# A change to a kernel

A Trainium2 kernel in Tile. Each change is traced through the code before it is run; then its result is given, and at the end why.

## The reference

~~~python
import numpy as np
import jax
import jax.numpy as jnp
def _softmax(x, axis=-1):
    return jax.nn.softmax(x, axis=axis)
def _gelu(x):
    return jax.nn.gelu(x, approximate=True)
def _silu(x):
    return jax.nn.silu(x)
def _sigmoid(x):
    return jax.nn.sigmoid(x)
def _layernorm(x, axis=-1, eps=1e-05):
    m = jnp.mean(x, axis=axis, keepdims=True)
    v = jnp.var(x, axis=axis, keepdims=True)
    return (x - m) / jnp.sqrt(v + eps)
def _scatter_add(tgt, idx, src, axis=0):
    return tgt.at[idx].add(src)
def _segment_sum(src, seg, n):
    return jax.ops.segment_sum(src, seg, n)
kernel_name = 'mk_adaln_ffn_d1_seqx_r4_4a0a41'
def setup_inputs(seed: int=0):
    np.random.seed(seed)
    _w = jnp.asarray
    def _rec_inputs():
        import jax
        import jax.numpy as jnp
        _rk = jax.random.key(seed)
        x = -7.109e-05 + 0.9999 * jax.random.normal(jax.random.fold_in(_rk, 1), (2, 1024, 256), jnp.float32)
        _lenS = 1024 - jax.random.randint(jax.random.fold_in(_rk, 7), (2,), 0, max(1, 1024 // 4) + 1, jnp.int32)
        _lenS2 = 1024 - jax.random.randint(jax.random.fold_in(_rk, 8), (2,), 0, max(1, 1024 // 4) + 1, jnp.int32)
        cond_1024 = 0.00191187 + 0.999416 * jax.random.normal(jax.random.fold_in(_rk, 11), (2, 256), jnp.float32)
        return (x, cond_1024)
    x, cond_1024 = _rec_inputs()
    def _L0_cond_setup():
        import jax, jax.numpy as jnp
        import numpy as np
        N, T, D, H = (64, 64, 256, 256)
        key = jax.random.key(seed)
        k1, k2, k3, k4 = jax.random.split(key, 4)
        x = jax.random.normal(k1, (N, T, D), dtype=jnp.float32)
        h0 = jax.random.normal(k2, (N, H), dtype=jnp.float32)
        Wx = jax.random.normal(k3, (D, H), dtype=jnp.float32) / jnp.sqrt(jnp.float32(D))
        Wh = jax.random.normal(k4, (H, H), dtype=jnp.float32) / jnp.sqrt(jnp.float32(H))
        b = jnp.zeros((H,), dtype=jnp.float32)
        return {'x': x, 'h0': h0, 'Wx': Wx, 'Wh': Wh, 'b': b}
    _L0_cond_all = _L0_cond_setup()
    _L0_cond_in = {k: v for k, v in _L0_cond_all.items() if k in ('Wx', 'Wh', 'b')}
    del _L0_cond_all
    def _L0_ffn_setup():
        import jax, jax.numpy as jnp
        import numpy as np
        B, S, H = (2, 512, 256)
        E, I, K = (8, 1024, 2)
        def _moe_forward(x, gate_w, wg, wu, wd):
            b, s, h = x.shape
            x_flat = x.reshape(-1, h)
            logits = x_flat @ gate_w.T
            top_v, top_i = jax.lax.top_k(logits, K)
            probs = jax.nn.softmax(top_v.astype(jnp.float32), axis=-1).astype(logits.dtype)
            one_hot = jax.nn.one_hot(top_i, E, dtype=probs.dtype)
            combine = jnp.einsum('tk,tke->et', probs, one_hot)
            def body(acc, ws):
                wge, wue, wde, we = ws
                hidden = jax.nn.silu(x_flat @ wge.T) * (x_flat @ wue.T)
                return (acc + we[:, None] * (hidden @ wde.T), None)
            out, _ = jax.lax.scan(body, jnp.zeros_like(x_flat), (wg, wu, wd, combine))
            return out.reshape(b, s, h)
        key = jax.random.key(seed)
        ks = jax.random.split(key, 5)
        scale_h = 1.0 / np.sqrt(H)
        scale_i = 1.0 / np.sqrt(I)
        x = jax.random.normal(ks[0], (B, S, H), dtype=jnp.float32)
        gate_w = jax.random.normal(ks[1], (E, H), dtype=jnp.float32) * scale_h
        wg = jax.random.normal(ks[2], (E, I, H), dtype=jnp.float32) * scale_h
        wu = jax.random.normal(ks[3], (E, I, H), dtype=jnp.float32) * scale_h
        wd = jax.random.normal(ks[4], (E, H, I), dtype=jnp.float32) * scale_i
        return {'x': x, 'gate_w': gate_w, 'wg': wg, 'wu': wu, 'wd': wd}
    _L0_ffn_all = _L0_ffn_setup()
    _L0_ffn_in = {k: v for k, v in _L0_ffn_all.items() if k in ('gate_w', 'wg', 'wu', 'wd')}
    del _L0_ffn_all
    return {'x': x, 'cond_1024': cond_1024, 'L0_cond_Wx': _L0_cond_in['Wx'], 'L0_cond_Wh': _L0_cond_in['Wh'], 'L0_cond_b': _L0_cond_in['b'], 'L0_ffn_gate_w': _L0_ffn_in['gate_w'], 'L0_ffn_wg': _L0_ffn_in['wg'], 'L0_ffn_wu': _L0_ffn_in['wu'], 'L0_ffn_wd': _L0_ffn_in['wd']}
def reference(x, cond_1024, L0_cond_Wx, L0_cond_Wh, L0_cond_b, L0_ffn_gate_w, L0_ffn_wg, L0_ffn_wu, L0_ffn_wd):
    import jax
    import jax.numpy as jnp
    def _L0_cond_ref(x, h0, Wx, Wh, b):
        import jax, jax.numpy as jnp
        import numpy as np
        N, T, D, H = (64, 64, 256, 256)
        xW = jnp.einsum('ntd,dh->nth', x, Wx) + b
        def step(prev_h, xw_t):
            next_h = jnp.tanh(xw_t + prev_h @ Wh)
            return (next_h, next_h)
        _, hs = jax.lax.scan(step, h0, jnp.swapaxes(xW, 0, 1))
        return jnp.swapaxes(hs, 0, 1)
    def _L0_ffn_ref(x, gate_w, wg, wu, wd):
        import jax, jax.numpy as jnp
        import numpy as np
        B, S, H = (2, 512, 256)
        E, I, K = (8, 1024, 2)
        def _moe_forward(x, gate_w, wg, wu, wd):
            b, s, h = x.shape
            x_flat = x.reshape(-1, h)
            logits = x_flat @ gate_w.T
            top_v, top_i = jax.lax.top_k(logits, K)
            probs = jax.nn.softmax(top_v.astype(jnp.float32), axis=-1).astype(logits.dtype)
            one_hot = jax.nn.one_hot(top_i, E, dtype=probs.dtype)
            combine = jnp.einsum('tk,tke->et', probs, one_hot)
            def body(acc, ws):
                wge, wue, wde, we = ws
                hidden = jax.nn.silu(x_flat @ wge.T) * (x_flat @ wue.T)
                return (acc + we[:, None] * (hidden @ wde.T), None)
            out, _ = jax.lax.scan(body, jnp.zeros_like(x_flat), (wg, wu, wd, combine))
            return out.reshape(b, s, h)
        return _moe_forward(x, gate_w, wg, wu, wd)
    x = x + _L0_ffn_ref(_L0_cond_ref(x, cond_1024, L0_cond_Wx, L0_cond_Wh, L0_cond_b), L0_ffn_gate_w, L0_ffn_wg, L0_ffn_wu, L0_ffn_wd)
    return x
_drawn_inputs = setup_inputs
def setup_inputs(seed=0):
    import zlib
    import numpy as np
    out = dict(_drawn_inputs(seed))
    spreads = {'L0_cond_b': (0.0, 0.1)}
    factors = {}
    for name, (base, spread) in spreads.items():
        noise = np.random.default_rng([zlib.crc32(name.encode()), seed]).standard_normal(out[name].shape)
        drawn = base * np.exp(spread * noise) if base else spread * noise
        out[name] = jnp.asarray(drawn.astype(out[name].dtype))
    for name, factor in factors.items():
        out[name] = (out[name] * factor).astype(out[name].dtype)
    return out
~~~

## The kernel

This version passes the check below.

~~~python
from contextlib import ExitStack
import concourse.bass as bass
import concourse.tile as tile
from concourse import mybir
from concourse.bass import ds
from concourse._compat import with_exitstack
F32 = mybir.dt.float32
F32R = mybir.dt.float32r
F16 = mybir.dt.float16
I32 = mybir.dt.int32
U32 = mybir.dt.uint32
AF = mybir.ActivationFunctionType
ALU = mybir.AluOpType
AX = mybir.AxisListType
PSUM = bass.MemoryType.PSUM
DRAM = bass.MemoryType.DRAM
P = 128
D = 256
NT = 2048
L = 16
R = 16
E = 8
FF = 1024
NIC = FF // P
SPE = NT // P
MT = 4
KO = 3
ROW = D + E
S0 = 8
S16 = 28
GRP = 4
NA = 8
ET = 2
PIECES = (4, 6, 8, 10, 12, 14)
TOL = 2.0**-18
SLOW = (0, 2)
class InOrder:
    def __init__(self, tc, engine):
        self.tc, self.engine = tc, engine
    def __getattr__(self, name):
        f = getattr(self.engine, name)
        return lambda *a, **k: self.tc.keep_in_program_order(f(*a, **k))
@with_exitstack
def rnn_moe(ctx, tc, xT, xrows, h0T, Wx, Wh, b, gw, W, out):
    nc = tc.nc
    pe = tc.keep_in_program_order
    vec, act, pool = (InOrder(tc, e) for e in (nc.vector, nc.scalar, nc.gpsimd))
    cst = ctx.enter_context(tc.tile_pool(name="cst", bufs=1))
    dram = ctx.enter_context(tc.tile_pool(name="dram", bufs=1, space=DRAM))
    ov = ctx.enter_context(tc.tile_pool(name="ov", bufs=1))
    wctx = ctx.enter_context(ExitStack())
    rows_d = dram.tile([NT, ROW], F32, name="rows_d")
    rows_e = dram.tile([NA * P, ROW], F32, name="rows_e")
    ig = cst.tile([P, 2, P + E], F32, name="ig")
    ident = cst.tile([P, P], F32, name="ident")
    iota_i = cst.tile([P, P], I32, name="iota_i")
    iota_f = cst.tile([P, P], F32, name="iota_f")
    part_i = cst.tile([P, R], I32, name="part_i")
    tokp1 = cst.tile([P, R], F32, name="tokp1")
    iota_m = cst.tile([P, P, 2 * GRP], F16, name="iota_m")
    tok16 = cst.tile([P, R, 2], F16, name="tok16")
    trash = cst.tile([P, E * SPE // MT, MT], F32, name="trash").rearrange("p a b -> p (a b)")
    trash_i = cst.tile([P, E * SPE // MT, MT], I32, name="trash_i")
    upper = cst.tile([P, P], F16, name="upper")
    ones16 = cst.tile([P, P], F16, name="ones16")
    base = cst.tile([P, E], F16, name="base")
    last = cst.tile([P, E, SPE - MT], F32, name="last")
    nc.gpsimd.iota(iota_i, pattern=[[1, P]], base=0, channel_multiplier=0)
    nc.gpsimd.iota(part_i, pattern=[[P, R]], base=1, channel_multiplier=1)
    nc.gpsimd.iota(trash_i, pattern=[[0, E * SPE // MT], [P, MT]], base=NT + 1, channel_multiplier=1)
    def constants(part):
        if part == 0:
            vec.tensor_copy(iota_f, iota_i)
            vec.tensor_copy(tokp1, part_i)
            vec.tensor_scalar(ident, iota_f, 1.0, tokp1[:, 0:1], ALU.add, ALU.is_equal)
        elif part == 1:
            vec.tensor_scalar(upper, iota_f, 1.0, tokp1[:, 0:1], ALU.add, ALU.is_gt)
            vec.tensor_copy(ig[:, 0, 0:P], ident)
            vec.tensor_copy(ig[:, 1, E : P + E], ident)
            vec.tensor_copy(iota_m, iota_f.unsqueeze(2).to_broadcast([P, P, 2 * GRP]))
        elif part == 2:
            vec.tensor_copy(tok16, tokp1.unsqueeze(2).to_broadcast([P, R, 2]))
            vec.tensor_copy(trash, trash_i.rearrange("p a b -> p (a b)"))
            vec.memset(ones16, 1.0)
            vec.tensor_scalar(base, iota_f[:, 0:E], float(SPE), None, ALU.mult)
        else:
            v = last.rearrange("p e t -> p (e t)")
            vec.tensor_scalar(v, iota_f[:, 0 : E * (SPE - MT)], float(P), float(MT * P), ALU.mult, ALU.add)
            vec.scalar_tensor_tensor(last, iota_f[:, 0:E].unsqueeze(2).to_broadcast([P, E, SPE - MT]), float(MT * P), last, ALU.mult, ALU.add)
    wpool = wctx.enter_context(tc.tile_pool(name="wpool", bufs=2))
    rawp = wctx.enter_context(tc.tile_pool(name="rawp", bufs=3))
    hidp = wctx.enter_context(tc.tile_pool(name="hidp", bufs=4))
    gp = wctx.enter_context(tc.tile_pool(name="gp", bufs=13))
    rt = wctx.enter_context(tc.tile_pool(name="rt", bufs=2))
    pgu = wctx.enter_context(tc.tile_pool(name="pgu", bufs=4, space=PSUM))
    ptp = wctx.enter_context(tc.tile_pool(name="ptp", bufs=2, space=PSUM))
    py = wctx.enter_context(tc.tile_pool(name="py", bufs=1, space=PSUM))
    def pgu_tile():
        return pgu.tile([P, 512], F32, name="pgu_t", tag="pgu")
    def ptr_tile():
        return ptp.tile([P, 512], F32, name="ptr", tag="ptr")
    def y_tile(i):
        return py.tile([P, 512], F32, name=f"yb{i}")
    def raw_tile():
        return rawp.tile([P, 2048], F32, name="raw", tag="raw")
    def split_tiles():
        t = {}
        for nm in ("gu_g", "gu_u"):
            t[nm] = [wpool.tile([P, 2, FF], F32R, name=f"{nm}{i}", tag=f"{nm}{i}") for i in range(2)]
        t["d"] = [wpool.tile([P, NIC, D], F32R, name=f"wd{i}", tag=f"wd{i}") for i in range(2)]
        return t
    def flat(t):
        return t.rearrange("p a c -> p (a c)")
    NAMES = ("gu_g", "gu_u", "d")
    def split_piece(t, raws, n, eng):
        c, o = n // 2, n % 2 * 1024
        hi, lo = (flat(v)[:, o : o + 1024] for v in t[NAMES[c]])
        raw = raws[c][:, o : o + 1024]
        pe(nc.scalar.copy(hi, raw))
        pe(eng.tensor_tensor(lo, raw, hi.bitcast(F32), ALU.subtract))
    inv = cst.tile([P, P], F32, name="inv")
    gidx = cst.tile([P, P], I32, name="gidx")
    sidx = cst.tile([P, P], I32, name="sidx")
    flags = cst.tile([P, 4], F32, name="flags")
    flags_i = cst.tile([P, 4], I32, name="flags_i")
    inv_e = cst.tile([P, ET], F32, name="inv_e")
    def gather_index(gi, v):
        vec.tensor_scalar(gi, v, -1.0, 0.0, ALU.add, ALU.max)
    def scatter_index(si, v, e_):
        vec.scalar_tensor_tensor(e_, v, 0.0, trash[:, 0 : v.shape[1]], ALU.is_equal, ALU.mult)
        vec.scalar_tensor_tensor(si, v, -1.0, e_, ALU.add, ALU.add)
    early = split_tiles()
    hall = [flat(t).bitcast(F32).rearrange("p (r c) -> p r c", r=R) for t in early["gu_g"]]
    xs = [flat(t).bitcast(F32) for t in early["gu_u"]]
    spare = [flat(t) for t in early["d"]]
    w_first = split_tiles()
    xp = wctx.enter_context(tc.tile_pool(name="xp", bufs=2))
    def token_parts(pool, n):
        return [pool.tile([P, 2, n * P], F32R, name=f"{nm}{n}") for nm in ("xhi", "xlo")]
    def transpose_tokens(x, tiles, which, ks, pt=None, engines=(nc.scalar, nc.vector)):
        n = len(ks) * len(which) * P
        pt = ptr_tile()[:, 0:n] if pt is None else pt[:, 0:n]
        pt = pt.rearrange("p (k i c) -> p k i c", k=len(ks), i=len(which))
        for m, k in enumerate(ks):
            for j, i in enumerate(which):
                pe(nc.tensor.transpose(pt[:, m, j, :], tiles[i][:, k * (P + E) : k * (P + E) + P], ident))
        c = slice(which[0] * P, (which[-1] + 1) * P)
        kk = slice(ks[0], ks[-1] + 1)
        pf = pt.rearrange("p k i c -> p k (i c)")
        hi, lo = (t[:, kk, c] for t in x)
        engines[0].copy(hi, pf)
        engines[1].tensor_tensor(lo, pf, hi.bitcast(F32), ALU.subtract)
    c1 = wctx.enter_context(ExitStack())
    rp = c1.enter_context(tc.tile_pool(name="rp", bufs=1))
    hp = c1.enter_context(tc.tile_pool(name="hp", bufs=3))
    rows2 = ov.tile([P, GRP * ROW], F32, name="rows2")
    wx = rp.tile([P, 2, D], F32, name="wx")
    wh = rp.tile([P, 2, D], F32, name="wh")
    bs = rp.tile([P, 2], F32, name="bs")
    h0 = rp.tile([P, 2, 2], F32, name="h0")
    zl = cst.tile([P, P], F32, name="zl")
    warm = rt.tile([P, 1], F32, name="warm")
    vec.memset(zl, 0.0)
    def load_x(eng, a, c):
        for k in range(2):
            eng.dma_start(xs[k][:, a:c], xT[k * P : (k + 1) * P, a:c])
    nc.sync.dma_start(wx, Wx.rearrange("(k p) h -> p k h", p=P))
    load_x(act, 1024, 1280)
    nc.sync.dma_start(bs, b.rearrange("(j p) -> p j", p=P))
    act.activation(warm, zl[:, 0:1], AF.Tanh)
    for c in range(4):
        constants(c)
    load_x(nc.sync, 1280, 1536)
    nc.sync.dma_start(h0, h0T.rearrange("(k p) b -> p k b", p=P))
    nc.sync.dma_start(wh, Wh.rearrange("(k p) h -> p k h", p=P))
    for a, c in ((1536, 2048), (0, 512), (512, 1024)):
        load_x(nc.sync, a, c)
    gwv = gw.rearrange("(k p) e -> p k e", p=P)
    nc.sync.dma_start(ig[:, 0, P : P + E], gwv[:, 0, :])
    nc.sync.dma_start(ig[:, 1, 0:E], gwv[:, 1, :])
    def start_output():
        nc.sync.dma_start(out[0:NT, :], xrows)
        nc.sync.dma_start(out[NT : NT + MT * P, :], xrows[0 : MT * P, :])
    wh16 = rp.tile([P, 2, D], F16, name="wh16")
    wxs = [rp.tile([P, 2, D], F32R, name=f"wx{i}") for i in range(2)]
    xparts = [
        [spare[0][:, o + i * 512 : o + (i + 1) * 512].rearrange("p (k t) -> p k t", k=2) for i in range(2)]
        for o in (0, 1024)
    ]
    xw = [
        hidp.tile([P, 512], F32R, name=nm, tag=nm).bitcast(F32).rearrange("p (j i t) -> p j i t", j=2, i=2)
        for nm in ("hh", "hl")
        for _ in range(4)
    ]
    acc = [[pgu_tile()[:, 0:P] for j in range(2)] for a in range(2)]
    pos_ps = y_tile(0)[:, 0 : (GRP + 1) * E].rearrange("p (i e) -> p i e", e=E)
    inv_ps = y_tile(1)[:, 0:P]
    def fl(t):
        return t.rearrange("p b q -> p (b q)")
    def bq(t):
        return t.rearrange("p (b q) -> p b q", b=2)
    for _ in range(2):
        for a in range(2):
            for j in range(2):
                pe(nc.tensor.matmul(acc[a][j], lhsT=zl, rhs=zl, start=True, stop=True, skip_group_check=True))
    order = [(S0 // 2 + m) % (R // 2) for m in range(R // 2)]
    def x_first(i):
        r = S0 + i
        pt = ptr_tile()[:, 0 : 2 * P].rearrange("p (j t) -> p j t", j=2)
        for j in range(2):
            for k in range(2):
                pe(nc.tensor.matmul(pt[:, j, :], lhsT=wx[:, k, j * P : (j + 1) * P], rhs=xs[k][:, r * P : (r + 1) * P], start=(k == 0), stop=(k == 1)))
        vec.tensor_tensor(xw[r // 2][:, :, i, :], pt, bs.unsqueeze(2).to_broadcast([P, 2, P]), ALU.add)
    def x_split(n, k, eng, low=pool):
        m = order[n]
        hi, lo = (t[:, k, :] for t in xparts[n % 2])
        x = xs[k][:, m * 2 * P : (m + 1) * 2 * P]
        (act.copy if eng is act else eng.tensor_copy)(hi, x)
        low.tensor_tensor(lo, x, hi.bitcast(F32), ALU.subtract)
    def x_product(n, j):
        m = order[n]
        pt = ptr_tile()[:, 0 : 2 * P]
        ops = [(wxs[a][:, k, j * P : (j + 1) * P], xparts[n % 2][c][:, k, :]) for k in range(2) for a, c in ((0, 0), (1, 0), (0, 1))]
        for i, (l, r) in enumerate(ops):
            pe(nc.tensor.matmul(pt, lhsT=l, rhs=r, start=(i == 0), stop=(i == len(ops) - 1)))
        return pt
    def x_store(n, j, pt):
        vec.tensor_scalar(xw[order[n]][:, j].rearrange("p i t -> p (i t)"), pt, bs[:, j : j + 1], None, ALU.add)
    def seed(s, fresh=None):
        sh = 3 - s // L
        r = s % L
        for j in range(2):
            to = bq(acc[s % 2][j])[:, :, sh:64]
            if j == 1 and fresh is not None:
                vec.tensor_scalar(to, bq(fresh[:, r % 2 * P : (r % 2 + 1) * P])[:, :, 0 : 64 - sh], bs[:, j : j + 1], None, ALU.add)
            else:
                copy = act.copy if j == 1 and s >= 50 else vec.tensor_copy
                copy(to, bq(xw[r // 2][:, j, r % 2, :])[:, :, 0 : 64 - sh])
    early_tiles, late_tiles = [], []
    NV = SPE - MT
    valid = ov.tile([P, E, NV], F32, name="valid")
    eq = ov.tile([P, P - ET], F32, name="eq")
    sel = ov.tile([P, R, E], F16, name="sel")
    hot_space = spare[1].bitcast(F16)
    groups = []
    for g in range(R // GRP):
        o = (g % 2) * 4 * GRP * P
        gr = {"r0": g * GRP, "n": GRP}
        space = rows2 if g == 2 else xs[g % 3 % 2][:, 0 : GRP * ROW]
        gr["rows"] = space.rearrange("p (i c) -> p i c", c=ROW)
        gr["am"], gr["bv"] = (hot_space[:, o + c * 2 * GRP * P : o + (c + 1) * 2 * GRP * P].rearrange("p (m i) -> p m i", m=P) for c in range(2))
        groups.append(gr)
    def route_tile(gr, r):
        i = r - gr["r0"]
        if i == 0:
            gr["mx"] = rt.tile([P, gr["n"], 8], F32, name="mx")
            gr["mi"] = rt.tile([P, gr["n"], 8], U32, name="mi")
        pt = ptr_tile()[:, 0:ROW]
        for k in range(2):
            pe(nc.tensor.matmul(pt[:, k * P : (k + 1) * P + E], lhsT=hall[k][:, r, :], rhs=ig[:, k, :], start=(k == 0), stop=(k == 1), skip_group_check=True))
        act.copy(gr["rows"][:, i, :], pt)
    def route_max(gr, r):
        i = r - gr["r0"]
        lg = gr["rows"][:, i, P : P + E]
        vec.max(gr["mx"][:, i, :], lg)
        vec.max_index(gr["mi"][:, i, :], gr["mx"][:, i, :], lg)
    def route_choice(gr):
        n = gr["n"]
        gr["oh"] = oh = rt.tile([P, n, 2, E], F32, name="oh")
        vec.tensor_tensor(
            oh,
            iota_f[:, 0:E].unsqueeze(1).unsqueeze(1).to_broadcast([P, n, 2, E]),
            gr["mi"][:, :, 0:2].unsqueeze(3).to_broadcast([P, n, 2, E]),
            ALU.is_equal,
        )
        vec.tensor_tensor(sel[:, gr["r0"] : gr["r0"] + n, :], oh[:, :, 0, :], oh[:, :, 1, :], ALU.add)
        gr["dl"] = dl = rt.tile([P, n], F32, name="dl")
        vec.tensor_tensor(dl, gr["mx"][:, :, 1], gr["mx"][:, :, 0], ALU.subtract)
    def rows_out(gr, cs):
        a, b = gr["r0"] * P, (gr["r0"] + gr["n"]) * P
        to = rows_e if b <= NA * P else rows_d
        for o, e in cs:
            nc.sync.dma_start(to[a:b, o:e].rearrange("(i p) c -> p i c", p=P), gr["rows"][:, :, o:e])
    def early_rows(g, eng):
        a, b = g * GRP * P, (g + 1) * GRP * P
        eng.dma_start(rows_d[a:b, :], rows_e[a:b, :])
    def route_exp(gr):
        gr["ex"] = rt.tile([P, gr["n"]], F32, name="ex")
        act.activation(gr["ex"], gr["dl"], AF.Exp)
    def route_position(gr):
        n, r0 = gr["n"], gr["r0"]
        w = n + 1
        ops = [(ones16, base.unsqueeze(1).to_broadcast([P, w, E]), pos_ps), (upper, sel[:, r0 : r0 + n, :], pos_ps[:, 0:n, :])]
        for r in range(r0 + n):
            m = max(0, r - r0 + 1)
            ops.append((ones16, sel[:, r : r + 1, :].to_broadcast([P, w - m, E]), pos_ps[:, m:w, :]))
        for m, (l, x, o) in enumerate(ops):
            pe(nc.tensor.matmul(
                o.rearrange("p i e -> p (i e)"), lhsT=l, rhs=x,
                start=(m == 0), stop=(m == len(ops) - 1), skip_group_check=True))
    def route_code(gr):
        n = gr["n"]
        rows = route_rows(gr)
        tmp = rt.tile([P, n, 2, E], F32, name="tmp")
        next(rows)
        vec.tensor_tensor(tmp, gr["oh"], pos_ps[:, 0:n, :].unsqueeze(2).to_broadcast([P, n, 2, E]), ALU.mult)
        code = rt.tile([P, n, 2], F32, name="code")
        next(rows)
        vec.tensor_reduce(code, tmp, AX.X, ALU.add)
        next(rows)
        big = 1.5 * 2.0**23 * P
        vv = rt.tile([P, n, 2], F32, name="vv")
        vec.tensor_scalar(vv, code, 0.5 - P / 2, big, ALU.add, ALU.add)
        gr["v16"] = v16 = rt.tile([P, n, 2], F16, name="v16")
        vec.tensor_scalar(v16, vv, -big, 1.0 / P, ALU.add, ALU.mult)
        gr["m16"] = m16 = rt.tile([P, n, 2], F16, name="m16")
        vec.scalar_tensor_tensor(m16, v16, -float(P), code, ALU.mult, ALU.add)
        if gr["r0"] + n == NA:
            vec.tensor_scalar(gap, pos_ps[:, n, 0:1], -1.0 / P, float(ET), ALU.mult, ALU.add)
            vec.tensor_scalar(base[:, 0:1], gap, 0.0, None, ALU.max)
    gap = ov.tile([P, 1], F32, name="gap")
    def route_onehot(gr, part):
        n, r0 = gr["n"], gr["r0"]
        sh = [P, P, 2 * n]
        def row(t):
            return t.rearrange("p i c -> p (i c)").unsqueeze(1).to_broadcast(sh)
        if part == 0:
            vec.tensor_tensor(gr["bv"], iota_m[:, :, 0 : 2 * n], row(gr["v16"]), ALU.is_equal)
        elif part == 1:
            eng = pool if gr["slow"] else vec
            eng.tensor_tensor(gr["bv"], gr["bv"], row(tok16[:, r0 : r0 + n, :]), ALU.mult)
        else:
            vec.tensor_tensor(gr["am"], iota_m[:, :, 0 : 2 * n], row(gr["m16"]), ALU.is_equal)
    def route_slots(gr, i):
        for c in range(2):
            first = gr["r0"] + i == 0 and c == 0
            last = gr["r0"] + i == R - 1 and c == 1
            pe(nc.tensor.matmul(inv_ps, lhsT=gr["am"][:, :, 2 * i + c], rhs=gr["bv"][:, :, 2 * i + c], start=first, stop=last, skip_group_check=True))
    def route_rows(gr):
        n, ex = gr["n"], gr["ex"]
        sm = rt.tile([P, n], F32, name="sm")
        vec.tensor_scalar(sm, ex, 1.0, None, ALU.add)
        yield
        pr = rt.tile([P, n, 2], F32, name="pr")
        vec.reciprocal(pr[:, :, 0], sm)
        yield
        vec.tensor_tensor(pr[:, :, 1], ex, pr[:, :, 0], ALU.mult)
        ohp = rt.tile([P, n, 2, E], F32, name="ohp")
        pool.tensor_tensor(ohp, gr["oh"], pr.unsqueeze(3).to_broadcast([P, n, 2, E]), ALU.mult)
        pool.tensor_tensor(gr["rows"][:, :, P : P + E], ohp[:, :, 0, :], ohp[:, :, 1, :], ALU.add)
        yield
    def gather(idx, rows=rows_d):
        xg = gp.tile([P, ROW], F32, name="xg")
        nc.gpsimd.indirect_dma_start(
            out=xg, out_offset=None, in_=rows[:, :],
            in_offset=bass.IndirectOffsetOnAxis(ap=idx, axis=0),
        )
        return xg
    def scatter(idx, y):
        return nc.gpsimd.indirect_dma_start(
            out=out[:, :], out_offset=bass.IndirectOffsetOnAxis(ap=idx, axis=0),
            in_=y, in_offset=None, compute_op=ALU.add,
        )
    def early_slots():
        vec.tensor_copy(inv_e, inv_ps[:, 0:ET])
        gather_index(gidx[:, 0:ET], inv_e)
        eq_e = rt.tile([P, ET], F32, name="eq_e")
        scatter_index(sidx[:, 0:ET], inv_e, eq_e)
        early_tiles.extend(gather(gidx[:, i : i + 1], rows_e) for i in range(ET))
    x4 = token_parts(xp, MT)
    def early_turn(i):
        transpose_tokens(x4, early_tiles, [i], [0, 1], pgu_tile(), (act, vec))
    def all_slots():
        gather_index(gidx[:, ET:P], inv_ps[:, ET:P])
        vec.tensor_copy(inv, inv_ps)
        late_tiles.extend(gather(gidx[:, i : i + 1]) for i in range(ET, MT))
        vec.tensor_tensor(valid, pos_ps[:, GRP, :].unsqueeze(2).to_broadcast([P, E, NV]), last, ALU.is_gt)
        scatter_index(sidx[:, ET:P], inv[:, ET:P], eq)
    first_raws = [{}, {}]
    def first_load(e, c):
        first_raws[e][c] = raw_tile()
        nc.sync.dma_start(first_raws[e][c], W[e][:, c * 2048 : (c + 1) * 2048])
    def first_weights(c, o):
        hi, lo = (flat(v) for v in w_first[NAMES[c]])
        raw = first_raws[0][c]
        cc = slice(o, o + 512)
        if c == 0:
            pool.tensor_copy(hi[:, cc], raw[:, cc])
        else:
            act.copy(hi[:, cc], raw[:, cc])
        (pool if c == 0 else vec).tensor_tensor(lo[:, cc], raw[:, cc], hi[:, cc].bitcast(F32), ALU.subtract)
    todo = {}
    def at(step, f, *args):
        todo.setdefault(step, []).append(lambda: f(*args))
    def run(step):
        for t in sorted(t for t in todo if t <= step):
            for f in todo.pop(t):
                f()
    for c in range(3):
        at(16 + c, first_load, 0, c)
        at(36 + 4 * c, first_load, 1, c)
        for o in range(4):
            at((22, 29, 37)[c] + 2 * o, first_weights, c, 512 * o)
    at(28, start_output)
    for g, gr in enumerate(groups):
        gr["slow"] = g in SLOW
        t0 = 48 + gr["r0"] + gr["n"]
        for r in range(gr["r0"], gr["r0"] + gr["n"]):
            at(r + 49, route_tile, gr, r)
            at(min(r + 50, 64), route_max, gr, r)
        if g == R // GRP - 1:
            at(64, route_choice, gr)
            at(64.1, route_exp, gr)
            at(64.1, act.activation, warm, zl[:, 0:1], AF.Silu)
            at(64, rows_out, gr, ((0, P), (P + E, ROW)))
            at(64.12, route_position, gr)
            at(64.12, route_code, gr)
            at(64.12, rows_out, gr, ((P, P + E),))
            at(64.15, route_onehot, gr, 0)
            at(64.15, route_onehot, gr, 1)
            at(64.3, route_onehot, gr, 2)
            for i in range(gr["n"]):
                at(66.6, route_slots, gr, i)
            continue
        at(t0 + 1, route_choice, gr)
        at(t0 + 1.5, route_exp, gr)
        at(t0 + 2, route_position, gr)
        at(t0 + 2, route_code, gr)
        at(t0 + 1.5, rows_out, gr, ((0, P), (P + E, ROW)))
        at(t0 + 2, rows_out, gr, ((P, P + E),))
        at(t0 + (3, 3, 4.05)[g], route_onehot, gr, 0)
        at(t0 + (3, 3, 4.05)[g], route_onehot, gr, 1)
        at((t0 + 4, t0 + 3, t0 + 4.15)[g], route_onehot, gr, 2)
        for i in range(gr["n"]):
            at(t0 + (5.5, 4.9, 6.6)[g], route_slots, gr, i)
    at(60.95, early_slots)
    at(63.9, early_turn, 0)
    at(64, early_turn, 1)
    at(56, early_rows, 0, nc.sync)
    at(64.9, early_rows, 1, act)
    at(66.6, all_slots)
    inj = {}
    for s, q in ((15, 2), (31, 1), (47, 0)):
        t = rp.tile([P, 2, 2, 64], F16 if s + 1 < S16 else F32, name=f"inj{s}")
        inj[s] = (t, q)
        if q:
            nc.gpsimd.memset(t[:, :, :, 0:q], 0.0)
        for k in range(2):
            nc.gpsimd.tensor_copy(t[:, k, :, q], h0[:, k, :])
    vec.tensor_copy(flat(wxs[0]), flat(wx))
    vec.tensor_tensor(flat(wxs[1]), flat(wx), flat(wxs[0]).bitcast(F32), ALU.subtract)
    for k in range(2):
        x_split(1, k, act, (vec, pool)[k])
    x_first(0)
    vec.tensor_copy(wh16, wh)
    x_first(1)
    seed(S0 + 1)
    x_store(1, 0, x_product(1, 0))
    prev = None
    for s in range(S0, 64):
        if s > S0:
            blocks = [(0, 0), (1, 0), (0, 1), (1, 1)] if s % 2 == 0 else [(0, 0), (0, 1), (1, 0), (1, 1)]
            w = wh16 if s < S16 else wh
            for i, (j, k) in enumerate(blocks):
                if i == 2:
                    run(s - 0.5)
                pe(nc.tensor.matmul(acc[s % 2][j], lhsT=w[:, k, j * P : (j + 1) * P], rhs=prev[k], start=False, stop=True, skip_group_check=True))
        n, late = (s - S0 + 3) // 2, None
        if n < R // 2:
            pt = x_product(n, (s - S0 + 3) % 2)
            if s % 2 == 0:
                late = n, 1, pt
            else:
                x_store(n, 0, pt)
        elif s < S16:
            pt = ptr_tile()[:, 0:P]
            for _ in range(2):
                pe(nc.tensor.matmul(pt, lhsT=zl, rhs=zl, start=True, stop=True))
        q0 = 0
        if s in inj:
            t, q = inj[s]
            q0 = q + 1
            dst = [t[:, k] for k in range(2)]
        elif s >= 48:
            dst = [bq(hall[k][:, s - 48, :]) for k in range(2)]
        else:
            half = s + 1 < S16
            t = hp.tile([P, 2, 2, 64], F16 if half else F32, name="h16" if half else "h32")
            dst = [t[:, k] for k in range(2)]
        if s == S0:
            q0 = 3 - s // L
            pool.memset(t[:, :, :, 0:q0], 0.0)
        for j in range(2):
            x = bq(xw[s // 2][:, j, s % 2, :])[:, :, 0 : 64 - q0] if s == S0 else bq(acc[s % 2][j])[:, :, q0:64]
            act.activation(dst[j][:, :, q0:64], x, AF.Tanh)
        prev = [fl(d) for d in dst]
        if s + 2 < 64:
            seed(s + 2, late and late[2])
        if late:
            x_store(*late)
        if s == S0:
            for k in range(2):
                x_split(2, k, act)
        n = (s - S0 + 6) // 2
        if n < R // 2:
            x_split(n, (s - S0) % 2, act)
        run(s)
    df = ov.tile([P, 2, 2, 63], F32, name="df")
    for k in range(2):
        vec.tensor_tensor(df[:, k], inj[47][0][:, k, :, 1:64], bq(hall[k][:, L - 1, :])[:, :, 0:63], ALU.subtract)
    c1.close()
    rank = ov.tile([P, E, NV], F32, name="rank")
    one = ov.tile([P, E, NV], F32, name="one")
    okm = ov.tile([P, 1], F32, name="okm")
    okh = ov.tile([P, 1], F16, name="okh")
    def starts_flag(ps):
        pe(nc.tensor.matmul(ps, lhsT=ones16, rhs=okh, start=True, stop=True))
        vec.tensor_scalar(flags[:, 0:1], ps, P - 0.5, None, ALU.is_lt)
    def starts_check():
        vec.tensor_tensor(df, df, df, ALU.mult)
        vec.tensor_scalar(df, df, TOL * TOL, None, ALU.is_le)
        vec.tensor_reduce(okm, df, AX.XYZ, ALU.min)
        vec.tensor_copy(okh, okm)
    def rank_tables():
        vec.memset(one, 1.0)
        vec.tensor_tensor_scan(flat(rank), flat(one), flat(valid), 0.0, ALU.mult, ALU.add)
        for c in range(2):
            vec.tensor_scalar(flags[:, 1 + c : 2 + c], rank[:, E - 1, NV - 1 : NV], -float(KO + c), 0.0, ALU.add, ALU.max)
        vec.tensor_tensor(flags[:, 3:4], flags[:, 0:1], flags[:, 1:2], ALU.add)
        vec.tensor_copy(flags_i, flags)
    def extra_tables(pool, kth, n):
        sh = [P, n, E, NV]
        bc = lambda t: t.unsqueeze(1).to_broadcast(sh)
        hit = pool.tile(sh, F32, name="hit")
        scr = pool.tile(sh, F32, name="scr")
        oinv = pool.tile([P, n], F32, name="oinv")
        oe = pool.tile([P, n], F32, name="oe")
        oeq = pool.tile([P, n], F32, name="oeq")
        oe_i = pool.tile([P, n], I32, name="oe_i")
        gi = pool.tile([P, n], I32, name="ogidx")
        si = pool.tile([P, n], I32, name="osidx")
        oh = pool.tile([P, n, E], F32, name="ooh")
        vec.tensor_tensor(hit, bc(rank), kth.unsqueeze(2).unsqueeze(2).to_broadcast(sh), ALU.is_equal)
        vec.tensor_tensor(hit, hit, bc(valid), ALU.mult)
        yield
        vec.tensor_tensor(scr, hit, bc(inv.rearrange("p (e j) -> p e j", e=E)[:, :, MT:SPE]), ALU.mult)
        vec.tensor_reduce(oinv, scr, AX.XY, ALU.add)
        yield
        vec.tensor_tensor(scr, hit, iota_f[:, 0:E].unsqueeze(1).unsqueeze(3).to_broadcast(sh), ALU.mult)
        vec.tensor_reduce(oe, scr, AX.XY, ALU.add)
        vec.tensor_copy(oe_i, oe)
        yield
        gather_index(gi, oinv)
        scatter_index(si, oinv, oeq)
        vec.tensor_tensor(oh, iota_f[:, 0:E].unsqueeze(1).to_broadcast([P, n, E]), oe.unsqueeze(2).to_broadcast([P, n, E]), ALU.is_equal)
        yield gi, si, oe_i, oh
    with ExitStack() as c2:
        yp = c2.enter_context(tc.tile_pool(name="yp", bufs=4))
        exp_ = c2.enter_context(tc.tile_pool(name="extra", bufs=2))
        def products(lhs_rhs, pt=None, terms=((0, 0), (1, 0), (0, 1)), first=True):
            if pt is None:
                pt = pgu_tile()
            for i, j in terms:
                for n, (a, b) in enumerate(lhs_rhs):
                    pe(nc.tensor.matmul(
                        pt, lhsT=a[i], rhs=b[j],
                        start=(first and i + j + n == 0), stop=(j == 1 and n == len(lhs_rhs) - 1), skip_group_check=True))
            return pt
        def gated(pg, pu):
            g = hidp.tile([P, 512], F32, name="g", bufs=2)[:, 0 : pg.shape[1]]
            nc.scalar.activation(g, pg, AF.Silu)
            nc.vector.tensor_tensor(g, g, pu, ALU.mult)
            return g
        def halves(src):
            n = src.shape[1]
            hh = hidp.tile([P, 512], F32R, name="hh")
            hl = hidp.tile([P, 512], F32R, name="hl") if n == 512 else hh[:, n : 2 * n]
            hh = hh[:, 0:n]
            nc.scalar.copy(hh, src)
            nc.vector.tensor_tensor(hl, src, hh.bitcast(F32), ALU.subtract)
            return hh, hl
        def pick(ts, k, c):
            return [t[:, k, c] for t in ts]
        class Unit:
            def __init__(u, e=None, t0=0, nt=MT, tiles=None, tab=None, k=0):
                u.main = e is not None
                u.tiles = [] if tiles is None else tiles
                u.e, u.tab, u.k = e, tab, k
                u.t0, u.nt = (t0, nt) if u.main else (0, 1)
                u.steps = NIC if u.main else 2
                u.hid, u.w, u.x, u.added = {}, None, None, []
                u.banks = lambda: [y_tile(i) for i in range(2 if u.nt == MT else 1)]
            def gather(u):
                if u.main:
                    sl = [slice(u.e * SPE + i, u.e * SPE + i + 1) for i in range(u.t0, u.t0 + u.nt)]
                    u.idx = [sidx[:, c] for c in sl]
                    if not u.tiles:
                        u.tiles.extend(gather(gidx[:, c]) for c in sl)
                    u.comb = [t[:, P + u.e : P + u.e + 1] for t in u.tiles]
                    return
                gi, si = u.tab[:2]
                u.idx = [si[:, u.k : u.k + 1]]
                u.tiles = [gather(gi[:, u.k : u.k + 1])]
            def load(u, c):
                if c == 0:
                    u.raws = {}
                    if u.main:
                        u.src = W[u.e]
                    else:
                        e = nc.values_load(u.tab[2][0:1, u.k : u.k + 1], engines=[mybir.EngineType.SP], min_val=0, max_val=E - 1)
                        u.src = W[ds(e, 1)].rearrange("a p c -> p (a c)")
                u.raws[c] = raw_tile()
                nc.sync.dma_start(u.raws[c], u.src[:, c * 2048 : (c + 1) * 2048])
            def piece(u, n, eng, after=None):
                if n == 0:
                    u.w = split_tiles()
                split_piece(u.w, u.raws, n, eng)
                if after is not None and n % 2 == 1:
                    after.load(n // 2)
            def turn(u):
                if u.x is None:
                    u.x = token_parts(xp if u.main else exp_, u.nt)
                if u.nt < MT:
                    for i in range(u.nt):
                        transpose_tokens(u.x, u.tiles, [i], [0, 1])
                else:
                    for k in range(2):
                        transpose_tokens(u.x, u.tiles, range(u.nt), [k])
                if not u.main:
                    t = exp_.tile([P, E], F32, name="cmt")
                    pe(nc.vector.tensor_tensor(t, u.tiles[0][:, P : P + E], u.tab[3][:, u.k, :], ALU.mult))
                    cm = exp_.tile([P, 1], F32, name="cm")
                    pe(nc.vector.tensor_reduce(cm, t, AX.X, ALU.add))
                    u.comb = [cm]
            def front(u, s, between=None):
                w, x = u.w, u.x
                if u.main:
                    c = slice(s * P, (s + 1) * P)
                    n = u.nt * P
                    pt = [None, None]
                    if n == 256:
                        t = pgu_tile()
                        pt = [t[:, 0:n], t[:, n : 2 * n]]
                    pairs = [[(pick(w[nm], k, c), pick(x, k, slice(0, n))) for k in range(2)] for nm in NAMES[:2]]
                    if between is None:
                        pg, pu = (products(ab, p) for ab, p in zip(pairs, pt))
                    else:
                        pg, pu = (products(ab, p, ((0, 0), (1, 0)), ab is pairs[0]) for ab, p in zip(pairs, pt))
                        between()
                        for ab, p in zip(pairs, (pg, pu)):
                            products(ab, p, ((0, 1),))
                else:
                    c = slice(s * 512, (s + 1) * 512)
                    a = slice(0, P)
                    pg, pu = (products([(pick(x, k, a), pick(w[nm], k, c)) for k in range(2)]) for nm in NAMES[:2])
                u.hid[s] = pg, pu
            def gate(u, s):
                u.hid[s] = gated(*u.hid[s])
                if u.main:
                    u.hid[s] = halves(u.hid[s])
            def middle(u, s):
                if not u.main:
                    pt = ptr_tile()
                    for i in range(4):
                        c = slice(i * P, (i + 1) * P)
                        pe(nc.tensor.transpose(pt[:, c], u.hid[s][:, c], ident))
                    u.hid[s] = halves(pt)
            def back(u, s, which=range(4)):
                if s == 0:
                    ys = [t.rearrange("p (m d) -> p m d", d=D) for t in u.banks()]
                    per = -(-u.nt // len(ys))
                    u.y = [(ys[i // per][:, i % per, :], i % per == 0) for i in range(u.nt)]
                h = u.hid[s]
                wd = u.w["d"]
                for i in range(u.nt if u.main else 4):
                    if i not in which:
                        continue
                    ic, m = (s, i) if u.main else (4 * s + i, 0)
                    yt, first = u.y[m]
                    for n, (a, b) in enumerate(((0, 0), (0, 1), (1, 0))):
                        pe(nc.tensor.matmul(
                            yt, lhsT=h[a][:, i * P : (i + 1) * P], rhs=wd[b][:, ic, :],
                            start=(ic == 0 and first and n == 0), stop=(ic == NIC - 1 and n == 2), skip_group_check=True))
                if s == u.steps - 1:
                    for i in range(u.nt):
                        if i not in which:
                            continue
                        y = yp.tile([P, D], F32, name="y")
                        nc.scalar.activation(y, u.y[i][0], AF.Copy, scale=u.comb[i])
                        ins = scatter(u.idx[i], y).ins
                        for o in u.added:
                            tc.declare_no_dep(ins, o, reason="a unit's tiles add to different rows")
                        u.added.append(ins)
        tables = extra_tables(ov, iota_f[:, 1 : KO + 2], KO + 1)
        units = [Unit(e=0, nt=ET, tiles=early_tiles), Unit(e=0, t0=ET, nt=MT - ET, tiles=late_tiles)]
        units[0].gather()
        units[0].banks = lambda: [pgu_tile()]
        units[0].w = units[1].w = w_first
        for i in range(2):
            units[i].x = [t[:, :, i * ET * P : (i + 1) * ET * P] for t in x4]
        for e in range(1, E):
            units.append(Unit(e=e))
            if E - 1 - KO <= e < E - 1:
                units.append(Unit(k=e - (E - 1 - KO)))
        units[2].raws = first_raws[1]
        units[-1].banks = lambda: [y_tile(0), ptr_tile(), y_tile(1), ptr_tile()]
        steps = [(i, s) for i, u in enumerate(units) for s in range(u.steps)]
        spare = Unit(k=KO)
        units.append(spare)
        done = []
        ahead = 2
        def piece(i, n, eng):
            units[i].piece(n, eng, units[i + 1] if i + 1 < len(units) else None)
        run(64)
        for n in range(len(steps)):
            i, s = steps[n]
            u = units[i]
            if n == 0:
                run(64.1)
            u.front(s, (lambda: run(64.12)) if n == 0 else None)
            run(64 + n + 0.15)
            u.gate(s)
            done.append((u, s))
            run(64 + n + 0.3)
            if n == 16:
                starts_check()
            elif n == 20:
                starts_flag(ptr_tile()[:, 0:1])
                rank_tables()
            elif 22 <= n < 26:
                tab = next(tables)
                for v in units:
                    v.tab = tab
            if n in PIECES:
                piece(2, PIECES.index(n), nc.vector)
            if s < 2 and i > 2:
                piece(i, 4 + s, nc.vector if u.main else nc.gpsimd)
            if i + 1 < len(units):
                if u.main and s == 2 and i > 0:
                    while ahead < len(units) and ahead <= i + 2 and (ahead == i + 1 or not units[i + 1].main):
                        units[ahead].gather()
                        ahead += 1
                if u.main and 2 <= s < 6 and i > 1:
                    piece(i + 1, s - 2, nc.vector)
                if not u.main:
                    piece(i + 1, 2 * s, nc.vector)
                    piece(i + 1, 2 * s + 1, nc.vector)
                if units[i + 1] is not spare and ((u.main and s == 6) or (not u.main and s == 0)):
                    if i == 0:
                        units[1].gather()
                    units[i + 1].turn()
            if 1 <= n <= len(steps):
                u, s = done[n - 1]
                u.middle(s)
            if 2 <= n < len(steps) - 2:
                u, s = done[n - 2]
                u.back(s)
            run(64 + n + 0.6)
        s = NIC - 4
        for i, which in ((s, range(4)), (s + 1, (0,)), (s + 2, (0,)), (s + 1, (1,)), (s + 3, (0,)), (s + 2, (1,)), (s + 3, (1,))):
            u.back(i, which)
        for t in (2, 3):
            for i in range(s + 1, NIC):
                u.back(i, (t,))
        spare.piece(4, nc.vector)
        spare.piece(5, nc.vector)
        def alone(u):
            u.turn()
            for s in range(2):
                u.front(s)
                u.gate(s)
            for s in range(2):
                u.middle(s)
                u.back(s)
        kc = ov.tile([P, 1], F32, name="kc")
        nc.vector.memset(kc, float(KO + 1))
        more = nc.values_load(flags_i[0:1, 1:2], min_val=0, max_val=E * NV)
        with tc.If(more > 0):
            alone(spare)
            rest = nc.values_load(flags_i[0:1, 2:3], min_val=0, max_val=E * NV)
            with tc.For_i(0, rest, 1):
                nc.vector.tensor_scalar(kc, kc, 1.0, None, ALU.add)
                *_, tab = extra_tables(exp_, kc, 1)
                u = Unit(tab=tab)
                u.gather()
                for c in range(3):
                    u.load(c)
                for n in range(6):
                    u.piece(n, nc.vector)
                alone(u)
    wctx.close()
    redo = nc.values_load(flags_i[0:1, 0:1], min_val=0, max_val=1)
    with tc.If(redo > 0):
        stepwise(tc, xT, xrows, h0T, Wx, Wh, b, W, out, ig, iota_f)
@with_exitstack
def stepwise(ctx, tc, xT, xrows, h0T, Wx, Wh, b, W, out, ig, iota_f):
    nc = tc.nc
    fp = ctx.enter_context(tc.tile_pool(name="fp", bufs=1))
    fw = ctx.enter_context(tc.tile_pool(name="fw", bufs=2))
    pa = ctx.enter_context(tc.tile_pool(name="pa", bufs=2, space=PSUM))
    xs = fp.tile([P, 2, NT], F32, name="fxs")
    wx = fp.tile([P, 2, D], F32, name="fwx")
    wh = fp.tile([P, 2, D], F32, name="fwh")
    bs = fp.tile([P, 2], F32, name="fbs")
    xw = fp.tile([P, 2, R, 2, 64], F32, name="fxw")
    hall = fp.tile([P, 2, R, 2, 64], F32, name="fhall")
    hs = fp.tile([P, 2, R, 2], F32, name="fhs")
    yacc = fp.tile([P, R, D], F32, name="fyacc")
    nc.sync.dma_start(xs, xT.rearrange("(k p) t -> p k t", p=P))
    nc.sync.dma_start(wx, Wx.rearrange("(k p) h -> p k h", p=P))
    nc.sync.dma_start(wh, Wh.rearrange("(k p) h -> p k h", p=P))
    nc.sync.dma_start(bs, b.rearrange("(j p) -> p j", p=P))
    nc.sync.dma_start(hs[:, :, R - 1, :], h0T.rearrange("(k p) b -> p k b", p=P))
    nc.sync.dma_start(yacc, xrows.rearrange("(r p) d -> p r d", p=P))
    for j in range(2):
        for g in range(4):
            pt = pa.tile([P, 512], F32, name="fpt")
            for k in range(2):
                nc.tensor.matmul(pt, lhsT=wx[:, k, j * P : (j + 1) * P], rhs=xs[:, k, g * 512 : (g + 1) * 512], start=(k == 0), stop=(k == 1))
            nc.vector.tensor_scalar(xw[:, j, 4 * g : 4 * g + 4].rearrange("p r b q -> p (r b q)"), pt, bs[:, j : j + 1], None, ALU.add)
    with tc.For_i(0, 64, 1) as q:
        xq = fw.tile([P, 2, R, 2], F32, name="fxq")
        nc.vector.tensor_copy(xq, xw[:, :, :, :, ds(q, 1)].rearrange("p j r b o -> p j r (b o)"))
        for r in range(R):
            pt = pa.tile([P, 2, 2], F32, name="fph")
            for j in range(2):
                for k in range(2):
                    nc.tensor.matmul(pt[:, j, :], lhsT=wh[:, k, j * P : (j + 1) * P], rhs=hs[:, k, (r - 1) % R, :], start=(k == 0), stop=(k == 1))
            pre = fw.tile([P, 2, 2], F32, name="fpre")
            nc.vector.tensor_tensor(pre, pt, xq[:, :, r, :], ALU.add)
            nc.scalar.activation(hs[:, :, r, :], pre, AF.Tanh)
        nc.vector.tensor_copy(hall[:, :, :, :, ds(q, 1)].rearrange("p j r b o -> p j r (b o)"), hs)
    hv = hall.rearrange("p k r b q -> p k (r b q)")
    comb = fp.tile([P, R, E], F32, name="fcomb")
    for r in range(R):
        lg = fw.tile([P, E], F32, name="flg")
        pt = pa.tile([P, E], F32, name="fpl")
        for k in range(2):
            nc.tensor.matmul(pt, lhsT=hv[:, k, r * P : (r + 1) * P], rhs=ig[:, k, (1 - k) * P : (1 - k) * P + E], start=(k == 0), stop=(k == 1))
        nc.vector.tensor_copy(lg, pt)
        mx = fw.tile([P, 8], F32, name="fmx")
        mi = fw.tile([P, 8], U32, name="fmi")
        mif = fw.tile([P, 2], F32, name="fmif")
        nc.vector.max(mx, lg)
        nc.vector.max_index(mi, mx, lg)
        nc.vector.tensor_copy(mif, mi[:, 0:2])
        pr = fw.tile([P, 4], F32, name="fpr")
        nc.vector.tensor_tensor(pr[:, 2:3], mx[:, 1:2], mx[:, 0:1], ALU.subtract)
        nc.scalar.activation(pr[:, 3:4], pr[:, 2:3], AF.Exp)
        nc.vector.tensor_scalar(pr[:, 2:3], pr[:, 3:4], 1.0, None, ALU.add)
        nc.vector.reciprocal(pr[:, 0:1], pr[:, 2:3])
        nc.vector.tensor_tensor(pr[:, 1:2], pr[:, 3:4], pr[:, 0:1], ALU.mult)
        oh = fw.tile([P, 2, E], F32, name="foh")
        for c in range(2):
            nc.vector.tensor_scalar(oh[:, c, :], iota_f[:, 0:E], mif[:, c : c + 1], pr[:, c : c + 1], ALU.is_equal, ALU.mult)
        nc.vector.tensor_tensor(comb[:, r, :], oh[:, 0, :], oh[:, 1, :], ALU.add)
    ec = fp.tile([P, 1], F32, name="fec")
    nc.vector.memset(ec, -1.0)
    with tc.For_i(0, E, 1) as e:
        w = fp.tile([P, 3 * NT], F32, name="fw_e")
        nc.sync.dma_start(w, W[ds(e, 1)].rearrange("a p c -> p (a c)"))
        nc.vector.tensor_scalar(ec, ec, 1.0, None, ALU.add)
        ohe = fw.tile([P, E], F32, name="fohe")
        nc.vector.tensor_scalar(ohe, iota_f[:, 0:E], ec, None, ALU.is_equal)
        cw = fw.tile([P, R, E], F32, name="fcw")
        nc.vector.tensor_tensor(cw, comb, ohe.unsqueeze(1).to_broadcast([P, R, E]), ALU.mult)
        ce = fw.tile([P, R], F32, name="fce")
        nc.vector.tensor_reduce(ce, cw, AX.X, ALU.add)
        for g in range(4):
            hid = fw.tile([P, NIC, 512], F32, name="fhid")
            for ic in range(NIC):
                gu = []
                for m in range(2):
                    pt = pa.tile([P, 512], F32, name="fpt")
                    for k in range(2):
                        o = m * 2 * FF + k * FF + ic * P
                        nc.tensor.matmul(pt, lhsT=w[:, o : o + P], rhs=hv[:, k, g * 512 : (g + 1) * 512], start=(k == 0), stop=(k == 1))
                    gu.append(pt)
                nc.scalar.activation(hid[:, ic, :], gu[0], AF.Silu)
                nc.vector.tensor_tensor(hid[:, ic, :], hid[:, ic, :], gu[1], ALU.mult)
            for i in range(4):
                r = 4 * g + i
                pt = pa.tile([P, D], F32, name="fpy")
                for ic in range(NIC):
                    o = 4 * FF + ic * D
                    nc.tensor.matmul(pt, lhsT=hid[:, ic, i * P : (i + 1) * P], rhs=w[:, o : o + D], start=(ic == 0), stop=(ic == NIC - 1))
                nc.vector.scalar_tensor_tensor(yacc[:, r, :], pt, ce[:, r : r + 1], yacc[:, r, :], ALU.mult, ALU.add)
    nc.sync.dma_start(out[0:NT, :].rearrange("(r p) d -> p r d", p=P), yacc)
_INS = ["xT", "xrows", "h0T", "Wx", "Wh", "b", "gw", "W"]
def kernel(x, cond_1024, L0_cond_Wx, L0_cond_Wh, L0_cond_b, L0_ffn_gate_w, L0_ffn_wg, L0_ffn_wu, L0_ffn_wd):
    import numpy as _np
    import concourse.bacc as _bacc
    import concourse.tile as _tile
    from concourse import mybir as _mybir
    from concourse.bass_utils import run_bass_kernel_spmd as _run
    x = _np.asarray(x)
    xr = x.reshape(2, 64, L, D)
    up = lambda w: _np.asarray(w).reshape(E, FF, 2, P).transpose(0, 3, 2, 1).reshape(E, P, 2 * FF)
    dn = _np.asarray(L0_ffn_wd).reshape(E, D, NIC, P).transpose(0, 3, 2, 1).reshape(E, P, NIC * D)
    ins = {
        "xT": xr.transpose(3, 2, 0, 1).reshape(D, NT),
        "xrows": xr.transpose(2, 0, 1, 3).reshape(NT, D),
        "h0T": _np.asarray(cond_1024).T,
        "Wx": L0_cond_Wx,
        "Wh": L0_cond_Wh,
        "b": L0_cond_b,
        "gw": _np.asarray(L0_ffn_gate_w).T,
        "W": _np.concatenate([up(L0_ffn_wg), up(L0_ffn_wu), dn], axis=2),
    }
    nc = _bacc.Bacc("TRN2", target_bir_lowering=False, num_devices=1)
    arrays, args = {}, []
    for name in _INS:
        a = _np.ascontiguousarray(ins[name])
        arrays[f"in_{name}_dram"] = a
        args.append(nc.dram_tensor(f"in_{name}_dram", a.shape, _mybir.dt.from_np(a.dtype), kind="ExternalInput").ap())
    out = nc.dram_tensor("out_0_dram", (NT + MT * P, D), _mybir.dt.float32, kind="ExternalOutput").ap()
    with _tile.TileContext(nc) as tc:
        rnn_moe(tc, *args, out)
    r = _run(nc, [arrays], core_ids=[0])
    got = r.results[0]["out_0_dram"][:NT]
    return _np.ascontiguousarray(got.reshape(L, 2, 64, D).transpose(1, 2, 0, 3).reshape(2, 1024, D))
~~~

## The check

Each version is built for the chip and then run in the instruction-level simulator with its race detector on. The run must end, and the outputs must be finite and agree with the reference within bounds. A version can fail by a data race, a semaphore race, a deadlock, NaN or inf, wrong values, a read of memory that it has not written, or a refusal by the build. The simulator fills memory that was never written with NaN and refuses most reads of bytes that still belong to an earlier tile. Tile gives a tile its slot at its first write; tiles of one tag take their slots in the order in which the code first writes them, while other ready work may be reordered; a deadlock over slots is found when the kernel is built. The race detector takes semaphore waits and drains, with what follows from them, as order. Queue order serves between TensorE's matmuls and transposes, except in the row-tile case below; on another engine it does not order a compute instruction's write after an earlier compute instruction's read, whatever the distance. It also counts as data races, when nothing orders them, two engines on one PSUM bank and 32-partition quadrant, reads included; two matmuls from different row tiles of one tiling mode into one bank and quadrant; and two Pool instructions in which different Q7 cores both read or both write the same 16 partitions, the cores being counted from each operand's start partition. A wait on an engine's compute instruction covers its earlier compute instructions. Most reads of SBUF or PSUM bytes last written under another tensor's name are refused, padding included.

## Change 1, to the kernel above

~~~diff
--- before.py
+++ after.py
@@ -424,10 +424,10 @@
             continue
         at(t0 + 1, route_choice, gr)
         at(t0 + 1.5, route_exp, gr)
-        at(t0 + 2, route_position, gr)
-        at(t0 + 2, route_code, gr)
+        at(t0 + (2, 2, 3)[g], route_position, gr)
+        at(t0 + (2, 2, 3)[g], route_code, gr)
         at(t0 + 1.5, rows_out, gr, ((0, P), (P + E, ROW)))
-        at(t0 + 2, rows_out, gr, ((P, P + E),))
+        at(t0 + (2, 2, 3)[g], rows_out, gr, ((P, P + E),))
         at(t0 + (3, 3, 4.05)[g], route_onehot, gr, 0)
         at(t0 + (3, 3, 4.05)[g], route_onehot, gr, 1)
         at((t0 + 4, t0 + 3, t0 + 4.15)[g], route_onehot, gr, 2)
~~~

### Trace

1. The diff has two hunks' worth of edits in one block of the `groups` loop.
 - `route_position` and `route_code` move from `t0 + 2` to `t0 + (2, 2, 3)[g]`. They touch `pos_ps` (bank of `y_tile(0)`), the `rt` tags `sm`, `pr`, `tmp`, `code`, `vv`, `v16`, `m16`, `ohp`, and `gr["rows"]` columns P:P+E.
 - `rows_out` for `((P, P + E),)` moves the same way. It reads the rows and writes DRAM `rows_d` or `rows_e`.

2. Which trips change? g=0 has t0=52 and stays at 54. g=1 has t0=56 and stays at 58. g=2 has r0=8, t0=60, and goes from 62 to 63. g=3 reaches `continue` first, so the 3-tuple is never indexed with 3. Only group 2 moves, by one step.

3. Is step 63 run at all, and in what order? The recurrence ends at s=63 with `run(s)`, so key 63 fires there, before `c1.close()`. Under key 63 the insertion order is group 2's position, code and rows_out, then group 3's `route_max` for r=13 and `route_tile` for r=14. Position precedes code, and code precedes the copy of P:P+E, as before.

4. Are group 2's inputs ready at 63? `route_max` for r=11 is at 61 and reads the logits; `route_choice` is also at 61, inserted after it, and writes `oh`, `dl` and `sel[:, 8:12]`. `route_exp` at 61.5 writes `ex`. The logits in rows2 are overwritten by the Pool add in `route_rows` only at 63, later than their readers. All inputs exist.

5. Could group 3 spoil group 2's data meanwhile? Group 3's `mx` and `mi` are first written at 62. Tags have bufs=2, so groups 2 and 3 hold different slots and group 3 replaces group 1, whose readers ended by 58. `oh` of group 3 is written at 64, `ex` at 64.1; both again take group 1's slots. Group 3's rows lie in `xs[0]`, group 2's in `rows2`. `sel[:, 12:16]` is written at 64 and group 2's position reads only `sel[:, 0:12]`. Nothing overlaps.

6. Does anything need group 2's results between 62 and 63? `early_slots` at 60.95 reads `inv_ps` after the slots of groups 0 and 1 (57.5 and 60.9) and gathers from `rows_e`, holding rows 0 to 1023; group 2 writes rows 1024 to 1535 of `rows_d`. `route_onehot` parts 0 and 1 for group 2 are at 64.05, part 2 at 64.15, slots at 66.6. So `v16` and `m16`, made at 63, still precede every reader.

7. Is `pos_ps` still used in sequence? Group 1 writes and reads it at 58, including `gap` and `base[:, 0:1]`. Group 2 restarts it at 63 with start=True on its first matmul, covering all (GRP+1)*E columns, and `route_code` reads it at 63. Group 3 restarts at 64.12. The Trainium skill says `first_mm` clears the bank's bits, and no other group is open in this bank: `inv_ps` sits in `y_tile(1)`, whose accumulation remains separate. The vector read before group 3's matmuls is a tracked dependency.

8. Slot rotation of `v16` and `m16`: group 2 at 63 takes group 0's slot, last read at 56 or before. Group 3 at 64.12 takes group 1's, last read at 59. Group 2's `m16` remains live until 64.15 in its own slot. No tag needs three live tiles.

9. Could the fixed program order close a cycle? TensorE has the s=63 recurrence matmuls, then group 2's position, then `route_tile` 14. Those position matmuls need `sel` and `base` from vector instructions issued at 61 and before. Vector `route_code` needs those matmuls and ACT's `ex` from 61.5. Pool's `ohp` needs `pr` from the vector queue. Every dependency points backwards in code order. `seed(s + 2)` does not run at 62 or 63, so nothing in the recurrence is entangled.

10. Pool neighbours: the two group 2 products now sit closer to `route_onehot` part 1 at 64.05, a Pool op as 2 is in `SLOW`. It reads `bv` and `tok16`, not `ohp`. All operands start at partition 0, so the cores keep their own partitions. The DRAM copy waits for the Pool add, and `all_slots` at 66.6 gathers from `rows_d` after the rows_out at 63; that dependency runs through tracked accesses to `rows_d`.

11. No shape, operand or space changes, and the arithmetic is identical. The riskiest moved access is the `v16`/`m16` write at 63 against the reads at 64.05 and 64.15, closed by program order and two slots. The forecast is that the version passes.

Verdict before the run: it passes the check (chance of passing: 96 in 100).

### Result

The version passed the check.

## Why change 1 passed

A near version gave wrong values:

~~~text
output 0 (2, 1024, 256): relative error 9.312e-02 (under 2e-2 is asked for); farthest at (0, 890, 147): -3.327694892883301 for -0.9597930908203125
~~~

From that version to this one:

~~~diff
--- before.py
+++ after.py
@@ -425,8 +425,8 @@
         at(t0 + 1, route_choice, gr)
         at(t0 + 1.5, route_exp, gr)
-        at(t0 + (2, 2, 2.5)[g], route_position, gr)
-        at(t0 + (2, 2, 2.5)[g], route_code, gr)
+        at(t0 + (2, 2, 3)[g], route_position, gr)
+        at(t0 + (2, 2, 3)[g], route_code, gr)
         at(t0 + 1.5, rows_out, gr, ((0, P), (P + E, ROW)))
-        at(t0 + 2, rows_out, gr, ((P, P + E),))
+        at(t0 + (2, 2, 3)[g], rows_out, gr, ((P, P + E),))
         at(t0 + (3, 3, 4.05)[g], route_onehot, gr, 0)
         at(t0 + (3, 3, 4.05)[g], route_onehot, gr, 1)
~~~

The move could most easily have broken columns `P:P+E` of group 2's rows. `route_tile` puts logits there with `act.copy(gr["rows"][:, i, :], pt)`, and the Pool add in `route_rows`, driven by `route_code`, replaces them with combine weights. `rows_out(gr, ((P, P + E),))` must be issued after that add. Here `t0` is 60, so position, code and this `rows_out` all carry key 63. `at` appends in that order and `run` calls them in that order, so the DMA is traced as a reader of the new bytes.

The near version put `route_code` at 62.5 and left `rows_out` at `t0 + 2`, which is 62. `run` sorts keys, so the copy to `rows_d` came first and carried raw logits; the later Pool add was only a write after a read. `u.comb` then scaled expert outputs by logits. That is an ordered program with wrong data, hence finite wrong values and no race. The message agrees: token 890 is 55*16 + 10, so it lies in row tile 10, and group 2 holds tiles 8 to 11. The deciding rule comes from the code: dependencies follow the order in which `run` issues the calls.

On a chip. No chip run of this version is shown, and a pass in the simulator leaves that open.

The trace in hindsight. Step 3 decided it: it records that position and code precede the copy of `P:P+E`. Step 10 adds that the DRAM copy waits for the Pool add. Recounted: keys 54, 58 and 63, rows 1024 to 1535, one-hots at 64.05 and 64.15, slots at 66.6. Step 11 ranks the `v16`/`m16` write as riskiest; the near version's message points instead at the `rows_out` order, already closed in step 3. The pass settles the doubts over the `rt` slots and over a cycle in the fixed program order for this build.

To carry over. When a keyed schedule moves a producer that overwrites a buffer in place, check that every copy out of those bytes still has an equal key appended later, or a larger key; otherwise the copy validly reads the old contents.
